# Lead-in loop of the attention pass: projection and chunk-transpose stages spread over several PSUM banks, with matching waits on the tensor engine

A Trainium2 kernel in raw Bass, reviewed for correctness before it was run.

## The reference

~~~python
import numpy as np
import jax
import jax.numpy as jnp
def _softmax(x, axis=-1):
    return jax.nn.softmax(x, axis=axis)
def _gelu(x):
    return jax.nn.gelu(x, approximate=True)
def _silu(x):
    return jax.nn.silu(x)
def _sigmoid(x):
    return jax.nn.sigmoid(x)
def _layernorm(x, axis=-1, eps=1e-05):
    m = jnp.mean(x, axis=axis, keepdims=True)
    v = jnp.var(x, axis=axis, keepdims=True)
    return (x - m) / jnp.sqrt(v + eps)
def _scatter_add(tgt, idx, src, axis=0):
    return tgt.at[idx].add(src)
def _segment_sum(src, seg, n):
    return jax.ops.segment_sum(src, seg, n)
kernel_name = 'mk_macaron_d1_jaxref_r4_2dcbd9'
def setup_inputs(seed: int=0):
    np.random.seed(seed)
    _w = jnp.asarray
    def _L0_attn_setup():
        import jax, jax.numpy as jnp
        import numpy as np
        B, S, E, H, KVH = (2, 256, 512, 16, 4)
        D = E // H
        RATIO = H // KVH
        NEG = -1e+30
        EPS = 1e-08
        LAM_INIT = 0.8 - 0.6 * float(np.exp(-0.3 * 0))
        def _rope(t):
            d2 = t.shape[-1]
            theta = 1.0 / 10000.0 ** (jnp.arange(0, d2, 2, dtype=jnp.float32) / d2)
            ang = jnp.arange(t.shape[1], dtype=jnp.float32)[:, None] * theta[None, :]
            cos = jnp.cos(ang)[None, :, None, :]
            sin = jnp.sin(ang)[None, :, None, :]
            tr = t.reshape(*t.shape[:-1], d2 // 2, 2)
            re, im = (tr[..., 0], tr[..., 1])
            out = jnp.stack([re * cos - im * sin, re * sin + im * cos], axis=-1)
            return out.reshape(t.shape)
        key = jax.random.key(seed)
        ks = jax.random.split(key, 10)
        sc = 0.02
        return {'x': jax.random.normal(ks[0], (B, S, E), jnp.float32), 'Wq': jax.random.normal(ks[1], (E, 2 * H * D), jnp.float32) * sc, 'Wk': jax.random.normal(ks[2], (E, 2 * KVH * D), jnp.float32) * sc, 'Wv': jax.random.normal(ks[3], (E, KVH * D), jnp.float32) * sc, 'Wo': jax.random.normal(ks[4], (E, E), jnp.float32) * sc, 'lq1': jax.random.normal(ks[5], (H, D), jnp.float32) * 0.1, 'lq2': jax.random.normal(ks[6], (H, D), jnp.float32) * 0.1, 'lk1': jax.random.normal(ks[7], (H, D), jnp.float32) * 0.1, 'lk2': jax.random.normal(ks[8], (H, D), jnp.float32) * 0.1, 'rms_w': jnp.ones((D,), jnp.float32)}
    _L0_attn_in = _L0_attn_setup()
    def _L0_ffn_setup():
        import jax, jax.numpy as jnp
        import numpy as np
        NUM_EXPERTS = 16
        C = 1.0
        key = jax.random.key(seed)
        k1, k2, k3 = jax.random.split(key, 3)
        b, s, h = (4, 512, 512)
        return {'x': jax.random.normal(k1, (b, s, h), dtype=jnp.float32), 'router_w': jax.random.normal(k2, (h, NUM_EXPERTS), dtype=jnp.float32) * 0.02, 'router_b': jnp.zeros((NUM_EXPERTS,), dtype=jnp.float32), 'expert_w': jax.random.normal(k3, (h, h), dtype=jnp.float32) * 0.02, 'expert_b': jnp.zeros((h,), dtype=jnp.float32)}
    _L0_ffn_in = _L0_ffn_setup()
    _d = {'L0_attn_x': _L0_attn_in['x'], 'L0_attn_Wq': _L0_attn_in['Wq'], 'L0_attn_Wk': _L0_attn_in['Wk'], 'L0_attn_Wv': _L0_attn_in['Wv'], 'L0_attn_Wo': _L0_attn_in['Wo'], 'L0_attn_lq1': _L0_attn_in['lq1'], 'L0_attn_lq2': _L0_attn_in['lq2'], 'L0_attn_lk1': _L0_attn_in['lk1'], 'L0_attn_lk2': _L0_attn_in['lk2'], 'L0_attn_rms_w': _L0_attn_in['rms_w'], 'L0_ffn_router_w': _L0_ffn_in['router_w'], 'L0_ffn_router_b': _L0_ffn_in['router_b'], 'L0_ffn_expert_w': _L0_ffn_in['expert_w'], 'L0_ffn_expert_b': _L0_ffn_in['expert_b']}
    _x0 = _d['L0_attn_x']
    _d['L0_attn_x'] = jax.random.normal(jax.random.fold_in(jax.random.key(seed), 1), (8, 512, 512), dtype=_x0.dtype)
    del _x0
    return _d
def reference(L0_attn_x, L0_attn_Wq, L0_attn_Wk, L0_attn_Wv, L0_attn_Wo, L0_attn_lq1, L0_attn_lq2, L0_attn_lk1, L0_attn_lk2, L0_attn_rms_w, L0_ffn_router_w, L0_ffn_router_b, L0_ffn_expert_w, L0_ffn_expert_b):
    def _L0_attn_ref(x, Wq, Wk, Wv, Wo, lq1, lq2, lk1, lk2, rms_w):
        import jax, jax.numpy as jnp
        import numpy as np
        B, S, E, H, KVH = (2, 256, 512, 16, 4)
        D = E // H
        RATIO = H // KVH
        NEG = -1e+30
        EPS = 1e-08
        LAM_INIT = 0.8 - 0.6 * float(np.exp(-0.3 * 0))
        def _rope(t):
            d2 = t.shape[-1]
            theta = 1.0 / 10000.0 ** (jnp.arange(0, d2, 2, dtype=jnp.float32) / d2)
            ang = jnp.arange(t.shape[1], dtype=jnp.float32)[:, None] * theta[None, :]
            cos = jnp.cos(ang)[None, :, None, :]
            sin = jnp.sin(ang)[None, :, None, :]
            tr = t.reshape(*t.shape[:-1], d2 // 2, 2)
            re, im = (tr[..., 0], tr[..., 1])
            out = jnp.stack([re * cos - im * sin, re * sin + im * cos], axis=-1)
            return out.reshape(t.shape)
        b, s, _ = x.shape
        q = (x @ Wq).reshape(b, s, H, 2 * D)
        k = (x @ Wk).reshape(b, s, KVH, 2 * D)
        v = (x @ Wv).reshape(b, s, KVH, D)
        q = _rope(q)
        k = _rope(k)
        k = jnp.repeat(k, RATIO, axis=2)
        v = jnp.repeat(v, RATIO, axis=2)
        qd = q.reshape(b, s, H, 2, D)
        kd = k.reshape(b, s, H, 2, D)
        energy = jnp.einsum('bqhad,bkhad->bahqk', qd, kd)
        causal = jnp.triu(jnp.ones((s, s), dtype=bool), 1)
        energy = jnp.where(causal, NEG, energy)
        scores = jax.nn.softmax(energy / np.sqrt(D), axis=-1)
        lam = (jnp.exp(jnp.sum(lq1 * lk1, -1)) - jnp.exp(jnp.sum(lq2 * lk2, -1)) + LAM_INIT)[None, :, None, None]
        diff = scores[:, 0] - lam * scores[:, 1]
        diff = jnp.where(causal, NEG, diff)
        diff = jax.nn.softmax(diff, axis=-1)
        att = jnp.einsum('bhqv,bvhd->bqhd', diff, v)
        att = att * jax.lax.rsqrt(jnp.mean(att * att, axis=-1, keepdims=True) + EPS) * rms_w
        att = att * (1.0 - LAM_INIT)
        return att.reshape(b, s, E) @ Wo
    def _L0_ffn_ref(x, router_w, router_b, expert_w, expert_b):
        import jax, jax.numpy as jnp
        import numpy as np
        NUM_EXPERTS = 16
        C = 1.0
        b, s, h = x.shape
        bs = b * s
        k = min(int(bs * C / NUM_EXPERTS), bs)
        xf = x.reshape(bs, h)
        logits = xf @ router_w + router_b
        S = jax.nn.softmax(logits, axis=-1)
        G, idx = jax.lax.top_k(S.T, k)
        tokens = xf[idx]
        out = jnp.einsum('ekh,hd->ekd', tokens, expert_w) + expert_b
        weighted = G[..., None] * out
        y = jnp.zeros((bs, h), dtype=x.dtype).at[idx.reshape(-1)].add(weighted.reshape(-1, h))
        return y.reshape(b, s, h)
    x = L0_attn_x
    x = x + 0.5 * _L0_ffn_ref(_layernorm(x, axis=-1), L0_ffn_router_w, L0_ffn_router_b, L0_ffn_expert_w, L0_ffn_expert_b)
    x = x + _L0_attn_ref(_layernorm(x, axis=-1), L0_attn_Wq, L0_attn_Wk, L0_attn_Wv, L0_attn_Wo, L0_attn_lq1, L0_attn_lq2, L0_attn_lk1, L0_attn_lk2, L0_attn_rms_w)
    x = x + 0.5 * _L0_ffn_ref(_layernorm(x, axis=-1), L0_ffn_router_w, L0_ffn_router_b, L0_ffn_expert_w, L0_ffn_expert_b)
    return x
_drawn_inputs = setup_inputs
def setup_inputs(seed=0):
    import zlib
    import numpy as np
    out = dict(_drawn_inputs(seed))
    spreads = {'L0_attn_rms_w': (1.0, 0.2), 'L0_ffn_router_b': (0.0, 0.8), 'L0_ffn_expert_b': (0.0, 0.1)}
    factors = {'L0_attn_Wq': 8.0,
     'L0_attn_Wk': 8.0,
     'L0_attn_lq1': 8.0,
     'L0_attn_lq2': 8.0,
     'L0_attn_lk1': 8.0,
     'L0_attn_lk2': 8.0}
    for name, (base, spread) in spreads.items():
        noise = np.random.default_rng([zlib.crc32(name.encode()), seed]).standard_normal(out[name].shape)
        drawn = base * np.exp(spread * noise) if base else spread * noise
        out[name] = jnp.asarray(drawn.astype(out[name].dtype))
    for name, factor in factors.items():
        out[name] = (out[name] * factor).astype(out[name].dtype)
    return out
~~~

## The kernel before

This version passed the check below.

Parts that the change does not touch are left out, as marked.

~~~python
from contextlib import ExitStack
import numpy as np
import concourse.bass as bass
from concourse import mybir
ALU = mybir.AluOpType
ACT = mybir.ActivationFunctionType
F32 = mybir.dt.float32
F16 = mybir.dt.float16
BF16 = mybir.dt.bfloat16
I32 = mybir.dt.int32
X = mybir.AxisListType.X
RMAX = bass.bass_isa.ReduceOp.max
ds = bass.ds
P = 128
B, S, E = 8, 512, 512
H, KVH = 16, 4
D = E // H
NT = B * S // P
TB = S // P
KT = E // P
NX = 16
NSEG = P // NX
CAP = B * S // NX
NQ, NK, NV = 2 * H * D, 2 * KVH * D, KVH * D
NQKV = NQ + NK + NV
PAIR = P * (TB + 1)
AHEAD = TB + 1
BEHIND = TB + 1
STEPS = 8
NC = (NQ + NK) // P
CQ = NQ // P
VR = 3
DV = D + 1
LAM_INIT = 0.8 - 0.6 * float(np.exp(-0.3 * 0))
LN_EPS, RMS_EPS, NEG = 1e-5, 1e-8, -1e30
W_EXP = 14
X_SCALE = 2.0 ** 11
R_SCALE = 2.0 ** -20
A_SCALE = 2.0 ** 13
TOP_BIT = 29
CREDIT = 16
C_ID = 0
C_COS = C_ID + P
C_SIN = C_COS + TB * 2 * D
C_MASK = C_SIN + TB * 2 * D
C_LOW = C_MASK + P
C_SAME = C_LOW + P
C_SEG = C_SAME + P
C_END = C_SEG + NSEG
SC_E, SC_R, SC_Q, SC_O = range(4)
class Signal:
    def __init__(self, sem, credit=CREDIT):
        self.sem, self.credit = sem, credit
    def start(self, eng):
        eng.sem_inc(self.sem, self.credit)
    def wait(self, eng, unit, apart=None):
        if isinstance(unit, tuple):
            eng.wait_ge(self.sem, unit[0] + (unit[1] + 1 + self.credit))
        else:
            eng.wait_ge(self.sem, unit + (1 + self.credit))
        if apart is not None:
            eng.sem_inc(apart, 1)
def run_steps(eng, units, per_turn, stages):
    last = max(lag for lag, _ in stages)
    peeled = max(1, -(-last // per_turn))
# ... lines 66 to 79 left out
class Place:
    def __init__(self, known, K, back, j, step):
        self.known, self.K, self.back, self.j, self.step = known, K, back, j, step
    def _get(self, name, make):
        key = (name, self.back)
        if key not in self.known:
            self.known[key] = make(self.K - 1 if self.back else self.K)
        return self.known[key]
    def units(self, per_pair, plus=0):
        key = ("units", per_pair)
        if key not in self.known:
            self.known[key] = self.K * (STEPS * per_pair)
        return self.known[key], per_pair * self.step + plus
    def heads(self, plus):
        if "heads" not in self.known:
            self.known["heads"] = self.K * (H // KVH)
        return self.known["heads"], plus - (H // KVH if self.back else 0)
    group = property(lambda self: self._get("group", lambda K: K & 3))
    first_head = property(lambda self: self._get("first_head", lambda K: (K & 3) * 4))
    batch_tile = property(lambda self: self._get("batch_tile", lambda K: (K >> 2) * TB))
    parity = property(lambda self: self._get("parity", lambda K: (K >> 2) & 1))
    q_slot = property(lambda self: self._get("q_slot", lambda K: (K & 7) * 8))
    k_slot = property(lambda self: self._get("k_slot", lambda K: (K & 7) * 2))
    v_ring = property(lambda self: self._get("v_ring", lambda K: (K >> 2) % VR))
def run_bodies(eng, attention, side, ahead):
    def body(K, tau, pi, pairs=True, more=True):
        known = {}
        for j in range(STEPS):
            for i in range(3):
                for lag, f in attention[i] if pairs else ():
                    back = j < lag
                    if not isinstance(K, int) or 0 <= K - back < NT:
                        f(Place(known, K, back, (j - lag) % STEPS, j - lag))
                for f in side.get(3 * j + i, ()):
                    f(tau, pi)
                for f in ahead.get(3 * j + i, ()):
                    if tau is not None and more:
                        f(tau + 1)
    for slot in sorted(ahead):
        for f in ahead[slot]:
            f(0)
    with eng.Fori(0, AHEAD) as tau:
        body(0, tau, None, pairs=False)
    body(0, AHEAD, None)
    with eng.Fori(1, BEHIND) as K:
        body(K, K + AHEAD, None)
    with eng.Fori(BEHIND, NT - AHEAD - 1) as K:
        body(K, K + AHEAD, K - BEHIND)
    body(NT - AHEAD - 1, NT - 1, NT - 1 - AHEAD - BEHIND, more=False)
    with eng.Fori(NT - AHEAD, NT) as K:
        body(K, None, K - BEHIND)
    body(NT, None, NT - BEHIND)
    with eng.Fori(NT + 1, NT + BEHIND) as K:
        body(K, None, K - BEHIND, pairs=False)
def program(nc, x, wqkv, wo, we, wr, lams, rms, rb, eb, consts, out, x1_d, x2_d, y2_d):
    top = ExitStack()
    def maker(ctx):
        def sb(name, shape, dt=F32):
            return ctx.enter_context(nc.sbuf_tensor(name, shape, dt))
        def ps(name, shape, dt=F32):
            return ctx.enter_context(nc.psum_tensor(name, shape, dt))
        def sem(name):
            return ctx.enter_context(nc.semaphore(name))
        return sb, ps, sem
    with top:
# ... lines 145 to 167 left out
        cw = sb("cw", [P, NT])
        def three(eng, acc, a_hi, a_lo, b_hi, b_lo, first=True, last=True):
            for k in range(KT):
                eng.matmul(acc, a_hi(k), b_hi(k), start=first and k == 0, stop=False)
# ... lines 172 to 174 left out
        with ExitStack() as ctx:
# ... lines 176 to 200 left out
            def _(sp):
# ... lines 202 to 207 left out
                for i in range(4):
                    sp.dma_start(lam_in[:, i, :], lams[i:i + 1, :].partition_broadcast(P)
                                 if False else lams[i:i + 1, :].broadcast_to([P, H * D])).then_inc(loaded, 16)
                sp.dma_start(rms_s[:, :], rms).then_inc(loaded, 16)
                sp.dma_start(rb_s[:, :], rb.broadcast_to([P, NX])).then_inc(loaded, 16)
# ... lines 213 to 279 left out
        class Norm:
# ... lines 281 to 291 left out
            def start_vector(self, dve):
                for s in (self.bn_done, self.mv_done, self.ve_done, self.xn_done, self.lo_done):
                    s.start(dve)
            def stats(self, dve, u, j):
                j = j % 4
                dve.bn_stats(self.bn[:, j, :], self.xs(j)).then_inc(self.bn_done.sem, 1)
# ... lines 298 to 300 left out
                dve.tensor_scalar(self.ve[:, j, :], self.mv[:, j, 1:2], LN_EPS, None, ALU.add)\
                   .then_inc(self.ve_done.sem, 1)
            def root(self, gp, u, j):
                j = j % 4
                self.ve_done.wait(gp, u)
                self.xn_done.wait(gp, u - 4)
                gp.tensor_tensor(self.rstd[:, j, :], self.ve[:, j, :], half[:, 0:1], ALU.pow)\
                  .then_inc(self.rstd_done.sem, 1)
            def normalise(self, dve, u, j):
                self.rstd_done.wait(dve, u)
                self.xt_done.wait(dve, u - 2)
                dve.tensor_scalar(self.xn[:, j % 2, :], self.xs(j % 4), self.mv[:, j % 4, 0:1], self.rstd[:, j % 4, :],
                                  ALU.subtract, ALU.mult).then_inc(self.xn_done.sem, 1)
            def turn(self, pe, u, j):
# ... lines 315 to 318 left out
                t.then_inc(self.xt_done.sem, 1)
            def high(self, ac, u, j):
                self.xt_done.wait(ac, u)
                ac.activation(self.hi(u, j), self.pt(j % 2), ACT.Copy, scale=X_SCALE).then_inc(self.hi_done.sem, 1)
            def low(self, dve, u, j):
                self.hi_done.wait(dve, u)
                dve.scalar_tensor_tensor(out=self.lo(u, j), in0=self.pt(j % 2), scalar=X_SCALE, in1=self.hi(u, j),
                                         op0=ALU.mult, op1=ALU.subtract).then_inc(self.lo_done.sem, 1)
        class Choice:
            def __init__(self, ctx, tag, bank):
                sb_, _, sem_ = maker(ctx)
                self.bank = bank
# ... lines 331 to 347 left out
            PRE, PER, ITER = 11, 5, TOP_BIT + 1
# ... lines 349 to 421 left out
            def tensor(self, pe, fill=None):
# ... lines 423 to 437 left out
                pe.matmul(self.bank(1)[:, 0:1], self.same, self.cnt[:, 0:1], start=True, stop=True)
                pe.matmul(self.bank(1)[:, 1:2], self.lower, self.cnt[:, 1:2], start=True, stop=True).then_inc(self.t, 1)
                pe.wait_ge(self.v, self.PRE + 1 + self.ITER * self.PER + 8)
                for c in range(TB):
# ... lines 442 to 444 left out
        with ExitStack() as ctx:
# ... lines 446 to 491 left out
            def _(dve):
                norm.start_vector(dve)
                x1_done.start(dve)
                def stats(u, j):
                    dve.wait_ge(xs_in[j], 16 * (u // 4) + 16 if isinstance(u, int) else (u - j) * 4 + 16)
                    norm.stats(dve, u, j)
                run_steps(dve, NT, 4, [(0, stats), (1, lambda u, j: norm.normalise(dve, u, j)),
# ... lines 499 to 503 left out
                def add(u, j):
                    y_out.wait(dve, u)
                    dve.wait_ge(xr_in[j], 16 * (u // 4) + 16 if isinstance(u, int) else (u - j) * 4 + 16)
                    yt = y[:, ds(u, 1), :].rearrange("p a e -> p (a e)")
                    dve.scalar_tensor_tensor(out=yt, in0=yt, scalar=cw[:, ds(u, 1)], in1=xs[:, j, :],
# ... lines 509 to 526 left out
            def _(pe):
# ... lines 528 to 536 left out
                def expert(u, j):
# ... lines 538 to 540 left out
                    three(pe, acc, lambda k: hi_at(u, k), lambda k: lo_at(u, k), lambda k: we_h[:, k, :],
                          lambda k: we_l[:, k, :], first=False).then_inc(expert_done.sem, 1)
                choice.tensor(pe, expert)
                for u in range(choice.ITER, NT):
                    expert(u, u % 2)
        with ExitStack() as ctx:
# ... lines 547 to 555 left out
            rot_t = asq = yb = scratch
            turned = sb2("turned", [P, 2, NC, P], F16)
            qs = sb2("qs", [P, 2 * 2 * H, S], F16)
            ks = sb2("ks", [P, 2 * 2 * KVH, S], F16)
            vs = sb2("vs", [P, VR * TB, KVH, DV])
            att = sb2("att", [P, 2 * TB, H, DV])
            ex = [sb2(f"ex{i}", [P, 2, PAIR]) for i in range(4)]
# ... lines 563 to 565 left out
            nbias = sb2("nbias", [P, 8, 2, 2])
            esum = sb2("esum", [P, 8, 2, 2])
            rsum = sb2("rsum", [P, 8, 2, 2])
            gam = sb2("gam", [P, 8, 2])
            dmax = sb2("dmax", [P, 8, 2])
            dbias = sb2("dbias", [P, 8, 2])
            ast = sb2("ast", [P, 4, H])
            an = sb2("an", [P, E])
            at = sb2("at", [P, 2, E], F16)
            x2 = sb2("x2", [P, E])
            xn2, xt2 = an, at
            bank = ps2("bank", [P, 8, 512])
            prep_bank, post_bank = bank[:, 4, :], bank[:, 5, :]
            prep_pair, post_pair = (b.bitcast(F16).rearrange("p (a n) -> p a n", a=2) for b in (prep_bank, post_bank))
            HEADS, ROWS = slice(0, E), slice(E, 2 * E)
            def sig(name, credit=CREDIT):
                return Signal(sem2(name), credit)
            x_in, st_done, ve_done, rstd_done, xn_done = sem2("x_in"), sig("st_done"), sig("ve_done"), sig(
                "rstd_done"), sig("xn_done")
            hi_done, lo_done, xt_done, xt_out = sig("hi_done"), sig("lo_done"), sig("xt_done"), sig("xt_out")
            rhi_done, rlo_done = sig("rhi_done"), sig("rlo_done")
            proj_done, rope_v, rope_done, v_done = sig("proj_done"), sig("rope_v"), sig("rope_done"), sig("v_done")
            rt_done, turned_out = sig("rt_done"), sig("turned_out")
            stacked_q, stacked_k = sem2("stacked_q"), sem2("stacked_k")
            ones_set = sem2("ones_set")
            e_done, max_done, bias_done, exp_done = sig("e_done"), sig("max_done"), sig("bias_done"), sig("exp_done")
# ... lines 592 to 607 left out
            CHUNKS = ((0, 4), (4, CQ), (CQ, NC))
# ... lines 609 to 625 left out
            def _(sp):
# ... lines 627 to 635 left out
                def stack(u, K):
                    ring, t = (u >> 2) & 1, u & 3
                    if K is not None:
                        e_done.wait(sp, 2 * pair(K, STEPS - 1) + 1)
                    turned_out.wait(sp, u * 3 + 2, apart_s)
                    for dst, order, c0, c1, done in ((qs, (0, 1, 0), 0, CQ, stacked_q),
                                                     (ks, (0, 0, 1), CQ, NC, stacked_k)):
                        to = dst[:, :, :].rearrange("p (r c i) (t s) -> p r c i t s", r=2, i=4, s=P)
                        for j, part in enumerate(order):
                            for i in range(4):
                                sp.dma_start(to[j * D:(j + 1) * D, ds(ring, 1), :, i, ds(t, 1), :]
                                             .rearrange("p r c t s -> p (r c) (t s)"),
                                             turned[i * D:(i + 1) * D, part, c0:c1, :]).then_inc(done, 16)
                def store(u):
                    x2_done.wait(sp, u, apart_s)
# ... lines 651 to 680 left out
            def _(dve):
# ... lines 682 to 731 left out
                def take_head(at):
# ... lines 733 to 738 left out
                    dve.tensor_copy(to[:, ds(at.parity, 1), :, ds(h, 1), :].rearrange("p r t h d -> p (r t) (h d)"),
                                    bank[:, 7, 0:TB * DV].rearrange("p (t d) -> p t d", t=TB)).then_inc(att_out.sem, 1)
                def only(want, f):
                    return lambda tau, pi: f((tau, pi)[want]) if (tau, pi)[want] is not None else None
                def prep(f):
                    return only(0, f)
                def post(f):
                    return only(1, f)
                def stats(u):
                    dve.wait_ge(x_in, u * 16 + 16)
                    dve.bn_stats(bn[:, :], xs[:, :]).then_inc(st_done.sem, 1)
# ... lines 750 to 752 left out
                    dve.tensor_scalar(mv[:, 2:3], mv[:, 1:2], LN_EPS, X_SCALE ** -2, ALU.add, ALU.mult)\
                       .then_inc(ve_done.sem, 1)
                def normalise(u):
                    rstd_done.wait(dve, u)
                    dve.tensor_scalar(xn[:, :], xs[:, :], mv[:, 0:1], mv[:, 3:4], ALU.subtract, ALU.mult)\
                       .then_inc(xn_done.sem, 1)
                def rope(n):
                    width = 512 if n < 2 else NK
                    heads = width // (2 * D)
                    def f(u, pi):
                        if u is None:
                            return
                        t = u & 3
                        if pi is not None:
                            ss_done.wait(dve, pi)
                            dve.wait_ge(y2_st, pi * 16 + 16)
                        src = prep_bank[:, 0:width]
                        proj_done.wait(dve, 3 * u + n)
                        rlo_done.wait(dve, 3 * u + n - 1)
                        cos = cst[:, ds(t * (2 * D) + C_COS, 2 * D)]
                        sin = cst[:, ds(t * (2 * D) + C_SIN, 2 * D)]
                        dve.tensor_tensor(rot[:, 0:width].rearrange("p (h f) -> p h f", h=heads),
                                          src.rearrange("p (h f) -> p h f", h=heads),
                                          cos.unsqueeze(1).broadcast_to([P, heads, 2 * D]), ALU.mult)
                        s4 = src.rearrange("p (h a r f) -> p h a r f", h=heads, a=2, r=2)
                        o4 = rot_t[:, 0:width].rearrange("p (h a r f) -> p h a r f", h=heads, a=2, r=2)
                        n4 = sin.rearrange("p (a r f) -> p a r f", a=2, r=2)
                        for r in range(2):
                            for a in range(2):
                                ins = dve.tensor_tensor(
                                    o4[:, :, a, r, :], s4[:, :, a, 1 - r, :],
                                    n4[:, a, r, :].unsqueeze(1).broadcast_to([P, heads, D // 2]), ALU.mult)
                        ins.then_inc(rope_v.sem, 1)
                    return f
                def head_sums(u):
# ... lines 788 to 819 left out
                    dve.tensor_scalar(xn2[:, :], x2[:, :], mv2[:, 0:1], mv2[:, 3:4], ALU.subtract, ALU.mult)\
                       .then_inc(xn2_done.sem, 1)
                def take_logits(u):
                    route_done.wait(dve, u)
                    dve.tensor_copy(logits[:, ds(u, 1), :].rearrange("p a n -> p (a n)"), post_bank[:, 0:NX])\
                       .then_inc(lg_out.sem, 1)
                run_bodies(dve,
                           [[(0, row_max(1)), (0, row_max(0)), (0, row_bias)],
                            [(4, diff_bias), (3, difference(0))],
                            [(8, take_head), (1, inv_sums), (1, gamma), (3, difference(1))]],
                           {1: [post(head_sums)], 3: [post(head_norm)], 6: [rope(0)], 11: [rope(1), post(add)],
                            12: [post(normalise2)], 16: [rope(2)], 19: [post(take_logits)]},
                           {18: [stats], 19: [normalise]})
            @blk.gpsimd
            def _(gp):
                for s in (rstd_done, rstd2_done, rope_done, masked, scaled, shifted, sq_done, ri_done, lo_done,
                          rlo_done, al_done, lo2_done):
                    s.start(gp)
                def mask(at):
                    j = at.j
                    gam_done.wait(gp, at.units(1), apart_p)
                    both = ex[j % 4][:, 0, :].rearrange("p (k n) -> p k n", n=P)
                    both = both[:, tiles(j)[0]::tiles(j)[1] + 1, :]
                    gp.affine_select(out=both, in_=both, compare_op=ALU.is_ge, fill=NEG, base=0,
                                     pattern=[[0, 2], [-1, P]], channel_multiplier=1).then_inc(masked.sem, 1)
# ... lines 845 to 850 left out
                def shift(at):
                    j = at.j
                    dbias_done.wait(gp, at.units(1), apart_p)
                    for i in range(2):
                        lo, hi = span(j, i)
                        gp.tensor_scalar(df[j % 4][:, lo:hi], df[j % 4][:, lo:hi], rsum[:, j, i, 0:1],
                                         dbias[:, j, i:i + 1], ALU.mult, ALU.add).then_inc(shifted.sem, 1)
                def prep(f):
                    return lambda tau, pi: f(tau) if tau is not None else None
                def post(f):
                    return lambda tau, pi: f(pi) if pi is not None else None
                def root(u):
                    ve_done.wait(gp, u)
                    xn_done.wait(gp, u - 1)
# ... lines 865 to 869 left out
                def rope_add(n):
                    width = 512 if n < 2 else NK
                    def f(u):
                        rope_v.wait(gp, 3 * u + n)
                        dst = rot[:, 0:width]
                        gp.tensor_tensor(dst, dst, rot_t[:, 0:width], ALU.add).then_inc(rope_done.sem, 1)
                    return f
                def low(u):
                    hi_done.wait(gp, u)
                    gp.tensor_tensor(split[:, 1, ROWS], xn[:, :], split[:, 0, ROWS], ALU.subtract)\
# ... lines 880 to 896 left out
                def square(tau, u):
# ... lines 898 to 900 left out
                    gp.wait_ge(y2_st, u * 16 + 16)
                    rope_done.wait(gp, 3 * (tau if tau is not None else NT) - 1)
                    raw = att[:, ds(u & 7, 1), :, 0:D].rearrange("p a h d -> p (a h) d")
                    gp.tensor_tensor(asq[:, :].rearrange("p (h d) -> p h d", h=H), raw, raw, ALU.mult)\
                      .then_inc(sq_done.sem, 1)
                def head_root(u):
                    de_done.wait(gp, u)
                    an_done.wait(gp, u - 1)
                    gp.tensor_tensor(ast[:, 3, :], ast[:, 2, :], half[:, :], ALU.pow).then_inc(ri_done.sem, 1)
                run_bodies(gp, [[(5, shift)], [(2, mask), (2, scale)], []],
                           {0: [square], 2: [post(head_root)], 5: [post(low_heads)], 7: [prep(rope_add(0))],
                            9: [prep(rope_low(0))], 11: [prep(rope_add(1)), post(root2)], 13: [prep(rope_low(1))],
                            15: [post(low2)], 16: [prep(rope_add(2))], 18: [prep(rope_low(2))]},
                           {19: [root], 22: [low]})
            @blk.scalar
            def _(ac):
                for s in (hi_done, xt_out, rhi_done, v_done, turned_out, exp_done, prob_done, ah_done, at_out, hi2_done,
                          xt2_out, y_out):
                    s.start(ac)
                reg = ac.alloc_register("energy_scale")
                ac.reg_load(reg, esc[0:1, SC_Q:SC_Q + 1].bitcast(I32))
                ac.wait_ge(ones_set, 1)
                def exps(i):
                    def f(at):
                        j = at.j
                        if i == 1:
# ... lines 927 to 933 left out
                def probs(i):
                    def f(at):
                        j = at.j
                        dt_done.wait(ac, at.units(2, i))
                        lo, hi = span(j, i)
                        ac.activation(pr[j % 2][:, lo:hi], bank[:, 6, 0:hi - lo], ACT.Exp).then_inc(prob_done.sem, 1)
                    return f
                def prep(f):
                    return lambda tau, pi: f(tau) if tau is not None else None
                def post(f):
                    return lambda tau, pi: f(pi) if pi is not None else None
                def high(tau):
                    xn_done.wait(ac, tau)
                    rt_done.wait(ac, 3 * tau - 2)
                    ac.copy(split[:, 0, ROWS], xn[:, :]).then_inc(hi_done.sem, 1)
                def rope_high(n):
                    width = 512 if n < 2 else NK
                    def f(tau, pi):
# ... lines 952 to 957 left out
                        if n == 0 and pi is not None:
                            ant_done.wait(ac, pi)
                            xt2_done.wait(ac, pi - 1)
                        ac.copy(split[:, 0, n * 512:n * 512 + width], rot[:, 0:width]).then_inc(rhi_done.sem, 1)
                    return f
                def high_heads(tau, pi):
                    if pi is None:
                        return
                    an_done.wait(ac, pi)
                    rt_done.wait(ac, 3 * (tau if tau is not None else NT) - 3)
                    xt2_done.wait(ac, pi - 1)
                    ac.copy(split[:, 0, HEADS], an[:, :]).then_inc(ah_done.sem, 1)
                def high2(tau, pi):
# ... lines 971 to 973 left out
                    ant_done.wait(ac, pi)
                    if tau is not None:
                        rt_done.wait(ac, 3 * tau)
                    ac.copy(split[:, 0, HEADS], xn2[:, :]).then_inc(hi2_done.sem, 1)
                def take_x(u):
                    xt_done.wait(ac, u)
                    proj_done.wait(ac, 3 * u - 1)
                    ac.copy(xt[:, :, :], prep_pair).then_inc(xt_out.sem, 1)
                def take_heads(u):
                    ant_done.wait(ac, u)
                    y_done.wait(ac, u - 1)
                    ac.copy(at[:, :, :], post_pair).then_inc(at_out.sem, 1)
                def take_x2(u):
                    xt2_done.wait(ac, u)
                    o_done.wait(ac, u)
                    ac.copy(xt2[:, :, :], post_pair).then_inc(xt2_out.sem, 1)
                def take_chunks(n):
                    c0, c1 = CHUNKS[n]
                    def f(u):
                        rt_done.wait(ac, 3 * u + n)
                        ac.wait_ge(stacked_k if c0 >= CQ else stacked_q, u * 192 + 16)
                        ac.copy(turned[:, :, c0:c1, :],
                                prep_pair[:, :, 0:(c1 - c0) * P].rearrange("p a (c s) -> p a c s", s=P))\
                          .then_inc(turned_out.sem, 1)
                    return f
                def values(u):
                    proj_done.wait(ac, 3 * u + 2)
                    rope_v.wait(ac, 3 * u + 2)
                    av_done.wait(ac, (u - 7) * STEPS)
                    ac.activation(vs[:, ds(u % (VR * TB), 1), :, 0:D].rearrange("p a g d -> p (a g) d"),
                                  prep_bank[:, NK:NK + NV].rearrange("p (g d) -> p g d", g=KVH),
                                  ACT.Copy, scale=inv[:, SC_Q:SC_Q + 1]).then_inc(v_done.sem, 1)
                def take_y(tau, u):
                    if u is None:
                        return
                    y_done.wait(ac, u)
                    ss_done.wait(ac, u)
                    if tau is not None:
                        rope_done.wait(ac, 3 * tau + 2)
                    ac.wait_ge(y2_st, u * 16 + 16)
                    ac.copy(yb[:, :], post_bank).then_inc(y_out.sem, 1)
                run_bodies(ac, [[(7, probs(1)), (0, exps(1)), (0, exps(0))], [(6, probs(0))], []],
                           {2: [prep(take_x)], 4: [high_heads], 7: [post(take_heads)], 9: [rope_high(0)],
                            12: [rope_high(1)], 13: [prep(take_chunks(0))], 14: [high2], 16: [prep(values)],
                            17: [rope_high(2), post(take_x2)], 19: [prep(take_chunks(1))], 22: [take_y],
                            23: [prep(take_chunks(2))]},
                           {21: [high]})
            @blk.tensor
            def _(pe):
                for s in (xt_done, xt2_done, proj_done, rt_done, e_done, dt_done, av_done, ant_done, o_done,
                          route_done, y_done):
                    s.start(pe)
                def energies(i):
                    def f(at):
                        j = at.j
                        if j == 0 and i == 1:
                            for s in (stacked_q, stacked_k):
                                pe.wait_ge(s, (at.batch_tile + TB) * 192 + 16)
                        if i == 1:
# ... lines 1033 to 1035 left out
                        for a in range(2):
# ... lines 1037 to 1039 left out
                            pe.matmul(out_e, q.rearrange("p a n -> p (a n)"), k.rearrange("p a n -> p (a n)"),
                                      start=True, stop=True)
                            mm = pe.matmul(out_e[:, n - P:n], ident_b[:, :], mask_b[:, :], start=False,
                                           stop=True, skip_group_check=True)
                        mm.then_inc(e_done.sem, 1)
                    return f
                def turn_diff(i):
                    def f(at):
# ... lines 1048 to 1051 left out
                        for k in range((hi - lo) // P):
                            tr = pe.transpose(bank[:, 6, k * P:(k + 1) * P],
                                              df[j % 4][:, lo + k * P:lo + (k + 1) * P], ident)
                        tr.then_inc(dt_done.sem, 1)
                    return f
                def weigh(at):
# ... lines 1058 to 1060 left out
                    if j == 0:
                        v_done.wait(pe, at.batch_tile + (TB - 1))
                    if j % 2 == 0:
                        att_out.wait(pe, at.heads(j // 2 - 1))
                    ring = vs[:, :, :, :].rearrange("p (r t) g d -> p r t g d", t=TB)
                    for i in range(2):
                        t, (lo, _) = tiles(j)[i], span(j, i)
                        for k in range(t + 1):
                            val = ring[:, ds(at.v_ring, 1), k, ds(at.group, 1), :].rearrange("p r g d -> p (r g d)")
                            mm = pe.matmul(bank[:, 7, t * DV:(t + 1) * DV],
                                           pr[j % 2][:, lo + k * P:lo + (k + 1) * P], val,
                                           start=(k == 0), stop=(k == t))
                    mm.then_inc(av_done.sem, 1)
                def prep(f):
                    return lambda tau, pi: f(tau) if tau is not None else None
                def post(f):
                    return lambda tau, pi: f(pi) if pi is not None else None
                def turn(pair_, cols, done):
                    for a in range(2):
                        for k in range(KT):
                            tr = pe.transpose(pair_[:, a, k * P:(k + 1) * P],
                                              split[:, a, cols.start + k * P:cols.start + (k + 1) * P], ident_h[:, :])
                    tr.then_inc(done.sem, 1)
                def parts(turned_, w_h, w_l, c0, c1):
                    return (lambda k: turned_[:, 0, k * P:(k + 1) * P], lambda k: turned_[:, 1, k * P:(k + 1) * P],
                            lambda k: w_h[:, k, c0:c1], lambda k: w_l[:, k, c0:c1])
                def turn_x(u):
                    turned_out.wait(pe, 3 * u - 1)
                    lo_done.wait(pe, u)
                    turn(prep_pair, ROWS, xt_done)
                def project(n):
                    width = 512 if n < 2 else NK + NV
                    def f(u):
                        xt_out.wait(pe, u)
                        if n > 0:
                            rope_v.wait(pe, 3 * u + n - 1)
                        if n == 2:
                            turned_out.wait(pe, 3 * u)
                        three(pe, prep_bank[:, 0:width], *parts(xt, wqkv_h, wqkv_l, n * 512, n * 512 + width))\
                            .then_inc(proj_done.sem, 1)
                    return f
                def turn_chunks(n):
                    c0, c1 = CHUNKS[n]
                    def f(u):
                        if n == 0:
                            rope_v.wait(pe, 3 * u + 1)
                        elif n == 1:
                            rope_v.wait(pe, 3 * u + 2)
                            v_done.wait(pe, u)
                        else:
                            turned_out.wait(pe, 3 * u + n - 1)
                        rlo_done.wait(pe, 3 * u + n)
                        for a in range(2):
                            for c in range(c0, c1):
                                tr = pe.transpose(prep_pair[:, a, (c - c0) * P:(c - c0 + 1) * P],
                                                  split[:, a, c * P:(c + 1) * P], ident_h[:, :])
                        tr.then_inc(rt_done.sem, 1)
                    return f
                def turn_heads(u):
                    y_out.wait(pe, u - 1)
                    al_done.wait(pe, u)
                    turn(post_pair, HEADS, ant_done)
                def product_o(u):
                    at_out.wait(pe, u)
                    three(pe, post_bank, *parts(at, wo_h, wo_l, 0, E)).then_inc(o_done.sem, 1)
                def turn_x2(u):
                    x2_done.wait(pe, u)
                    lo2_done.wait(pe, u)
                    turn(post_pair, HEADS, xt2_done)
                def route(u):
                    xt2_out.wait(pe, u)
                    three(pe, post_bank[:, 0:NX], *parts(xt2, wr_h, wr_l, 0, NX)).then_inc(route_done.sem, 1)
                def expert(u):
                    lg_out.wait(pe, u)
                    pe.matmul(post_bank, ones_b[:, :], bias_b[:, :], start=True, stop=False)
                    three(pe, post_bank, *parts(xt2, we_h, we_l, 0, E), first=False).then_inc(y_done.sem, 1)
                run_bodies(pe, [[(0, energies(1)), (0, energies(0)), (7, turn_diff(1))], [(8, weigh), (6, turn_diff(0))],
                                []],
                           {1: [prep(turn_x)], 3: [prep(project(0))], 6: [post(turn_heads)],
                            9: [prep(project(1)), post(product_o)], 12: [prep(turn_chunks(0))], 14: [prep(project(2))],
                            16: [post(turn_x2)], 18: [prep(turn_chunks(1)), post(route)], 20: [post(expert)],
                            21: [prep(turn_chunks(2))]}, {})
        with ExitStack() as ctx:
            sb3, ps3, sem3 = maker(ctx)
            x2a = sb3("c_x2", [P, NT, E])
            y2a = sb3("c_y2", [P, NT, E])
            cb = [ps3(f"ccb{i}", [P, E]) for i in range(2)]
            got = [sem3(f"got{i}") for i in range(8)]
            sent = sem3("sent")
            sum_done = Signal(sem3("sum_done"))
            choice2 = Choice(ctx, "d_", lambda i: cb[i][:, :])
            G = NT // 8
            out_g = out.rearrange("b (t p) e -> b p t e", p=P)
            blk = ctx.enter_context(nc.Block())
# ... lines 1155 to 1198 left out
def kernel(**inputs):
# ... lines 1200 to 1205 left out
    laid = {
# ... lines 1207 to 1213 left out
        "rms": np.tile(a["attn_rms_w"], P // D).reshape(P, 1),
# ... lines 1215 to 1219 left out
    for name, v in laid.items():
        arrays[f"in_{name}"] = np.ascontiguousarray(v)
        args.append(nc.dram_tensor(f"in_{name}", v.shape, mybir.dt.from_np(v.dtype), kind="ExternalInput").ap())
    args.append(nc.dram_tensor("out_0_dram", (B, S, E), F32, kind="ExternalOutput").ap())
    for name in ("x1_dram", "x2_dram", "y2_dram"):
        args.append(nc.dram_tensor(name, (B, S, E), F32, kind="Internal").ap())
# ... lines 1226 to 1229 left out
~~~

## The change

While the pipeline fills, no attention pairs and no output stages run, so PSUM banks 0 to 3 and the post bank stand idle. The change lets the three projections and the three chunk transposes of a tile use a bank each during those first `AHEAD` trips, instead of passing one after another through bank 4. A build-time flag `spread` selects the banks and replaces the tensor engine's waits with ones that guard each bank separately. From `body(0, AHEAD, None)` onward the single-bank scheme is used as before.

~~~diff
--- before.py
+++ after.py
@@ -100,9 +100,9 @@
     parity = property(lambda self: self._get("parity", lambda K: (K >> 2) & 1))
     q_slot = property(lambda self: self._get("q_slot", lambda K: (K & 7) * 8))
     k_slot = property(lambda self: self._get("k_slot", lambda K: (K & 7) * 2))
     v_ring = property(lambda self: self._get("v_ring", lambda K: (K >> 2) % VR))
-def run_bodies(eng, attention, side, ahead):
+def run_bodies(eng, attention, side, ahead, spread):
     def body(K, tau, pi, pairs=True, more=True):
         known = {}
         for j in range(STEPS):
             for i in range(3):
@@ -117,10 +117,12 @@
                         f(tau + 1)
     for slot in sorted(ahead):
         for f in ahead[slot]:
             f(0)
+    spread[0] = True
     with eng.Fori(0, AHEAD) as tau:
         body(0, tau, None, pairs=False)
+    spread[0] = False
     body(0, AHEAD, None)
     with eng.Fori(1, BEHIND) as K:
         body(K, K + AHEAD, None)
     with eng.Fori(BEHIND, NT - AHEAD - 1) as K:
@@ -574,10 +576,16 @@
             at = sb2("at", [P, 2, E], F16)
             x2 = sb2("x2", [P, E])
             xn2, xt2 = an, at
             bank = ps2("bank", [P, 8, 512])
-            prep_bank, post_bank = bank[:, 4, :], bank[:, 5, :]
-            prep_pair, post_pair = (b.bitcast(F16).rearrange("p (a n) -> p a n", a=2) for b in (prep_bank, post_bank))
+            post_bank = bank[:, 5, :]
+            prep_pair, post_pair = (bank[:, i, :].bitcast(F16).rearrange("p (a n) -> p a n", a=2) for i in (4, 5))
+            spread = [False]
+            def project_bank(n):
+                return bank[:, (4, 5, 0)[n] if spread[0] else 4, :]
+            def chunk_pair(n):
+                at = 1 + n if spread[0] else 4
+                return bank[:, at, :].bitcast(F16).rearrange("p (a n) -> p a n", a=2)
             HEADS, ROWS = slice(0, E), slice(E, 2 * E)
             def sig(name, credit=CREDIT):
                 return Signal(sem2(name), credit)
             x_in, st_done, ve_done, rstd_done, xn_done = sem2("x_in"), sig("st_done"), sig("ve_done"), sig(
@@ -765,9 +773,9 @@
                         t = u & 3
                         if pi is not None:
                             ss_done.wait(dve, pi)
                             dve.wait_ge(y2_st, pi * 16 + 16)
-                        src = prep_bank[:, 0:width]
+                        src = project_bank(n)[:, 0:width]
                         proj_done.wait(dve, 3 * u + n)
                         rlo_done.wait(dve, 3 * u + n - 1)
                         cos = cst[:, ds(t * (2 * D) + C_COS, 2 * D)]
                         sin = cst[:, ds(t * (2 * D) + C_SIN, 2 * D)]
@@ -828,9 +836,9 @@
                             [(4, diff_bias), (3, difference(0))],
                             [(8, take_head), (1, inv_sums), (1, gamma), (3, difference(1))]],
                            {1: [post(head_sums)], 3: [post(head_norm)], 6: [rope(0)], 11: [rope(1), post(add)],
                             12: [post(normalise2)], 16: [rope(2)], 19: [post(take_logits)]},
-                           {18: [stats], 19: [normalise]})
+                           {18: [stats], 19: [normalise]}, spread)
             @blk.gpsimd
             def _(gp):
                 for s in (rstd_done, rstd2_done, rope_done, masked, scaled, shifted, sq_done, ri_done, lo_done,
                           rlo_done, al_done, lo2_done):
@@ -910,9 +918,9 @@
                 run_bodies(gp, [[(5, shift)], [(2, mask), (2, scale)], []],
                            {0: [square], 2: [post(head_root)], 5: [post(low_heads)], 7: [prep(rope_add(0))],
                             9: [prep(rope_low(0))], 11: [prep(rope_add(1)), post(root2)], 13: [prep(rope_low(1))],
                             15: [post(low2)], 16: [prep(rope_add(2))], 18: [prep(rope_low(2))]},
-                           {19: [root], 22: [low]})
+                           {19: [root], 22: [low]}, spread)
             @blk.scalar
             def _(ac):
                 for s in (hi_done, xt_out, rhi_done, v_done, turned_out, exp_done, prob_done, ah_done, at_out, hi2_done,
                           xt2_out, y_out):
@@ -992,17 +1000,17 @@
                     def f(u):
                         rt_done.wait(ac, 3 * u + n)
                         ac.wait_ge(stacked_k if c0 >= CQ else stacked_q, u * 192 + 16)
                         ac.copy(turned[:, :, c0:c1, :],
-                                prep_pair[:, :, 0:(c1 - c0) * P].rearrange("p a (c s) -> p a c s", s=P))\
+                                chunk_pair(n)[:, :, 0:(c1 - c0) * P].rearrange("p a (c s) -> p a c s", s=P))\
                           .then_inc(turned_out.sem, 1)
                     return f
                 def values(u):
                     proj_done.wait(ac, 3 * u + 2)
                     rope_v.wait(ac, 3 * u + 2)
                     av_done.wait(ac, (u - 7) * STEPS)
                     ac.activation(vs[:, ds(u % (VR * TB), 1), :, 0:D].rearrange("p a g d -> p (a g) d"),
-                                  prep_bank[:, NK:NK + NV].rearrange("p (g d) -> p g d", g=KVH),
+                                  project_bank(2)[:, NK:NK + NV].rearrange("p (g d) -> p g d", g=KVH),
                                   ACT.Copy, scale=inv[:, SC_Q:SC_Q + 1]).then_inc(v_done.sem, 1)
                 def take_y(tau, u):
                     if u is None:
                         return
@@ -1016,9 +1024,9 @@
                            {2: [prep(take_x)], 4: [high_heads], 7: [post(take_heads)], 9: [rope_high(0)],
                             12: [rope_high(1)], 13: [prep(take_chunks(0))], 14: [high2], 16: [prep(values)],
                             17: [rope_high(2), post(take_x2)], 19: [prep(take_chunks(1))], 22: [take_y],
                             23: [prep(take_chunks(2))]},
-                           {21: [high]})
+                           {21: [high]}, spread)
             @blk.tensor
             def _(pe):
                 for s in (xt_done, xt2_done, proj_done, rt_done, e_done, dt_done, av_done, ant_done, o_done,
                           route_done, y_done):
@@ -1084,26 +1092,33 @@
                 def parts(turned_, w_h, w_l, c0, c1):
                     return (lambda k: turned_[:, 0, k * P:(k + 1) * P], lambda k: turned_[:, 1, k * P:(k + 1) * P],
                             lambda k: w_h[:, k, c0:c1], lambda k: w_l[:, k, c0:c1])
                 def turn_x(u):
-                    turned_out.wait(pe, 3 * u - 1)
+                    if spread[0]:
+                        rope_v.wait(pe, 3 * u - 3)
+                    else:
+                        turned_out.wait(pe, 3 * u - 1)
                     lo_done.wait(pe, u)
                     turn(prep_pair, ROWS, xt_done)
                 def project(n):
                     width = 512 if n < 2 else NK + NV
                     def f(u):
                         xt_out.wait(pe, u)
-                        if n > 0:
+                        if spread[0] and n == 2:
+                            v_done.wait(pe, u - 1)
+                        elif n > 0 and not spread[0]:
                             rope_v.wait(pe, 3 * u + n - 1)
-                        if n == 2:
+                        if n == 2 and not spread[0]:
                             turned_out.wait(pe, 3 * u)
-                        three(pe, prep_bank[:, 0:width], *parts(xt, wqkv_h, wqkv_l, n * 512, n * 512 + width))\
+                        three(pe, project_bank(n)[:, 0:width], *parts(xt, wqkv_h, wqkv_l, n * 512, n * 512 + width))\
                             .then_inc(proj_done.sem, 1)
                     return f
                 def turn_chunks(n):
                     c0, c1 = CHUNKS[n]
                     def f(u):
-                        if n == 0:
+                        if spread[0]:
+                            turned_out.wait(pe, 3 * u + n - 3)
+                        elif n == 0:
                             rope_v.wait(pe, 3 * u + 1)
                         elif n == 1:
                             rope_v.wait(pe, 3 * u + 2)
                             v_done.wait(pe, u)
@@ -1111,9 +1126,9 @@
                             turned_out.wait(pe, 3 * u + n - 1)
                         rlo_done.wait(pe, 3 * u + n)
                         for a in range(2):
                             for c in range(c0, c1):
-                                tr = pe.transpose(prep_pair[:, a, (c - c0) * P:(c - c0 + 1) * P],
+                                tr = pe.transpose(chunk_pair(n)[:, a, (c - c0) * P:(c - c0 + 1) * P],
                                                   split[:, a, c * P:(c + 1) * P], ident_h[:, :])
                         tr.then_inc(rt_done.sem, 1)
                     return f
                 def turn_heads(u):
@@ -1138,9 +1153,9 @@
                                 []],
                            {1: [prep(turn_x)], 3: [prep(project(0))], 6: [post(turn_heads)],
                             9: [prep(project(1)), post(product_o)], 12: [prep(turn_chunks(0))], 14: [prep(project(2))],
                             16: [post(turn_x2)], 18: [prep(turn_chunks(1)), post(route)], 20: [post(expert)],
-                            21: [prep(turn_chunks(2))]}, {})
+                            21: [prep(turn_chunks(2))]}, {}, spread)
         with ExitStack() as ctx:
             sb3, ps3, sem3 = maker(ctx)
             x2a = sb3("c_x2", [P, NT, E])
             y2a = sb3("c_y2", [P, NT, E])
~~~

## The check

The check is the build for the chip, then a run in the instruction-level simulator with its race detector on. The run must end, and the outputs must be finite and agree with the reference within bounds. The ways it can end:

A. it passes
B. a data race: two accesses to the same memory (SBUF, PSUM or DRAM) that nothing orders, a PSUM bank conflict among them
C. a semaphore race: a wait that different increments can meet, or an increment or clear that is not ordered with a wait and can change what the wait sees
D. deadlock or hang: instructions wait on each other for ever, whether the build finds the cycle, the simulator stops, or the run times out
E. NaN or inf turns up in an output or on the way
F. wrong values: finite, but they differ from the reference by more than the check allows
G. a read of memory that was never written or still holds another tile's data, or an access out of bounds
H. the build refuses the kernel: no space, an operand or instruction that the hardware rules do not allow, or a check of the builder such as low-precision accumulation
I. the chip stops the program with an error

## The review, before the run

The flag is Python state. `run_bodies` sets it around `with eng.Fori(0, AHEAD) as tau`, and every engine receives the same list. Each closure reads it when traced, so all engines agree on the banks. Tiles 0 to 4 are spread; tile 5 onward is not.

**Inside the spread loop**
- Bank 4: `turn_x(u)` waits `rope_v.wait(pe, 3 * u - 3)`, which is rope(0) of u-1, the last reader. `take_x(u-1)` is covered by the `xt_out` wait in `project(0)`. Safe.
- Bank 5: `project(1)` has no bank wait of its own. However, `turn_chunks(1)` of u-1 waited `rlo_done` 3(u-1)+1, which follows rope(1) of u-1. Safe.
- Bank 0: `project(2)` waits `v_done.wait(pe, u - 1)`. `values` itself waits `rope_v` 3u+2, so both readers are covered. Safe.
- Banks 1 to 3: `turned_out.wait(pe, 3 * u + n - 3)` is `take_chunks(n)` of u-1. Safe.
- `split` reuse: `rope_high(n)` of u follows `take_chunks` of u-1 on ScalarE, which waited `rt_done`. `high` still waits `rt_done` 3·tau-2.
- `xt` is guarded by `proj_done` 3u-1, `rot` by `rlo_done`, and `turned` by the stacked semaphores; these are unchanged.
- Credit: the lowest unit in the new waits is -3, a threshold of 14 against an initial 16. No wait cycle appears.
- Shapes: four chunks × 128 × two parts of F16 fill one bank. `project(2)` needs 384 fp32 columns. Both fit.
- Numerics and matmul start flags do not change.

**Leaving the loop**
- Bank 4: tile 5's `turn_x` waits `turned_out` unit 14, so it is safe.
- Bank 5: the first post work comes at K = 5, and the tensor engine has already waited `rlo_done` 13 for tile 4. Safe.
- Banks 0 to 3 pass to the energies, and this is the place to trust least.

In `body(0, AHEAD, None)`, attention functions run before side functions. After `turn_chunks(2)` of tile 4, the tensor engine therefore issues `energies(1)` and `energies(0)` for K = 0, j = 0. Only then does it reach `turn_x(5)` in slot 1, whose wait on `turned_out` 14 would have covered all of tile 4's chunks.

Visible waits before those energies:
- `pe.wait_ge(s, (at.batch_tile + TB) * 192 + 16)` is 784 for K = 0. Each tile adds 12 × 16 = 192 to each semaphore, so 784 means tiles 0 to 3 are stacked. Tile 4 is not included.
- The hidden wait under `if i == 1` should concern reuse of the energy banks by the previous step. At K = 0 the starting credit would satisfy it.
- `turn_chunks(2)` of tile 4 waited `turned_out` 11, which is tile 3. It also waited `rlo_done` 14, which follows `rope_high(2)` of tile 4 on ScalarE.

ScalarE's order for tile 4 is `take_chunks(0)` in slot 13, `values` in 16, `rope_high(2)` in 17, `take_chunks(1)` in 19, `high(5)` in 21 and `take_chunks(2)` in 23. The `rlo_done` wait therefore closes banks 0 and 1. It does not close bank 2, read by `take_chunks(1)`, or bank 3, read by `take_chunks(2)`.

Bank 3 is also late in time. `high(5)` waits on normalise(5), which needs root(5), and root(5) comes after `rope_low(2)` on GpSimd. `take_chunks(2)` sits behind all of that, while the tensor engine needs only `rope_low(2)` and the stacked counts.

Banks 4 to 7 have other owners, so energies live in banks 0 to 3. Step j = 0 covers five 128-column blocks for two values of `a`, which is 1280 fp32 columns. That exceeds two 512-column banks, so at least one of banks 2 and 3 is written under any layout.

The result is a tensor-engine write and a ScalarE read of one bank with nothing between them. The Trainium skill's PSUM page describes that as a bank collision, and tile 4's K chunks, or some of its Q chunks, could also be overwritten before the copy. The race detector should report it before any output comparison.

Chances: A 7%, B 84%, C 2%, D 2%, E 1%, F 2%, G 1%, H 1%, I 0%.

Forecast: B.

## The result

The version failed with a data race.

~~~text
PsumBankConflict: PSUM bank conflict (core 0): PE WRITE(bank) and the earlier Activation READ(bank) both use PSUM bank 2, partitions 0-31, and nothing orders them: the earlier instruction is Activation instruction #110 and engine PE is only synchronized with Activation instructions through #109. Two engines may not access one 2048-byte PSUM bank within the same 32-partition quadrant at the same time, reads included and whether or not their bytes overlap (here partitions 0-127 on Activation and 0-127 on PE): the bank is one single-ported RAM per partition and the hardware does not arbitrate. On trn2 the NEFF runs to completion and NRT reports TRAINIUM_NC_ERROR_TYPE_PSUM_COLLISION (NRT_EXEC_COMPLETED_WITH_ERR, code 1004), a colliding read can return corrupted data and a colliding Activation or DVE write is mostly dropped; measured for every pairing of a PE write, an Activation read or write and a DVE read or write in one block, clean across quadrants and across banks. Order the two with a semaphore wait, or put them on different banks. (neuron-cc's scheduler fences such pairs, in a pass concourse does not run; Tile serializes the accesses to each PSUM bank.)
Prior Instruction I-4995 : ACT TensorCopy wait:S[stacked_q]>=R[Activation_tmp_4966] out=[dt.float16@turned_set+512:[[2560, 128], [1280, 2], [1, 512]]] in=[dt.float16@bank_set+2048:[[8192, 128], [1, 1024]]]  update:S[turned_out]++1
Current Instruction I-6013 :  PE Matmult out=[dt.float32@bank_set+1024:[[4096, 128], [1, 128]]] in=[dt.float16@ks_set:[[8192, 96], [1, 128]], dt.float16@qs_set:[[32768, 96], [1, 128]]] start_tensor_calc=True stop_tensor_calc=True tile_size=(128, 128) tile_position=(0, 0) 
~~~

## The repair

A later version passed the same check. Against the failing version:

~~~diff
--- before.py
+++ after.py
@@ -1029,18 +1029,20 @@
             @blk.tensor
             def _(pe):
                 for s in (xt_done, xt2_done, proj_done, rt_done, e_done, dt_done, av_done, ant_done, o_done,
                           route_done, y_done):
                     s.start(pe)
                 def energies(i):
                     def f(at):
                         j = at.j
                         if j == 0 and i == 1:
+                            if isinstance(at.K, int) and at.K == 0:
+                                turned_out.wait(pe, 3 * AHEAD - 1)
                             for s in (stacked_q, stacked_k):
                                 pe.wait_ge(s, (at.batch_tile + TB) * 192 + 16)
                         if i == 1:
                             exp_done.wait(pe, at.units(4, 1 - 4))
                         t = tiles(j)[i]
                         n = P * (t + 1)
                         for a in range(2):
                             q = qs[0:K3, ds(at.q_slot + (2 * (j // 2) + a), 1), t * P:n]
                             k = ks[0:K3, ds(at.k_slot + a, 1), 0:n]
~~~

## Why

**The two instructions.** The prior instruction reads `bank_set+2048` as float16, which is byte 4096 of a partition, the start of bank 2. It writes `turned_set+512`, and 512 is chunk 4 times 128 columns. `CHUNKS[1]` is `(4, CQ)`, so this is `take_chunks(1)` reading `chunk_pair(1)`. Only `at = 1 + n if spread[0] else 4` puts that copy in bank 2, so it comes from the lead-in loop.

The current instruction writes `bank_set+1024` in float32, also byte 4096. It multiplies `qs` by `ks` over 128 columns with no offset in either, which is `energies` with K = 0, a = 0 and t = 0. The step is j = 0. At j = 1 the tensor engine would already have passed `turn_x(5)` in slot 1, which waits on `turned_out` unit 3·5 − 1 = 14.

**Why nothing ordered them.** Before the change every chunk copy read bank 4, and `energies` needed no order against those copies. The change moved the copies to banks 1 to 3. Inside the loop it guarded each bank against its next loop use with `turned_out.wait(pe, 3 * u + n - 3)`. The first user after the loop, `energies`, was left as it was.

In `body(0, AHEAD, None)` the attention functions of j = 0, i = 0 run before any side slot. The tensor engine therefore goes from `turn_chunks(2)` of tile 4 straight to `energies(1)` and `energies(0)`. By then it has met these waits:
- `turned_out` unit 12 + 2 − 3 = 11, which is the last copy of tile 3.
- `rlo_done` unit 14, which follows `rope_high(2)` of tile 4 on ScalarE.
- `stacked_q` and `stacked_k` at (0 + 4) · 192 + 16 = 784, which is tiles 0 to 3. Each tile gives 12 DMAs of 16.
- `exp_done.wait(pe, at.units(4, 1 - 4))`, a threshold of −3 + 17 = 14, already met by the starting credit of 16.

On ScalarE the copy `take_chunks(1)` (slot 19) comes directly after `rope_high(2)` (slot 17). This fits the message, which finds the tensor engine synchronized through #109 while the reader is #110. The waits cover all earlier tiles, so the unordered reader is tile 4's copy.

**The repair.** `turned_out.wait(pe, 3 * AHEAD - 1)` waits for unit 14, a count of 31: the credit of 16 plus 15 copies. Those are all the chunk copies of tiles 0 to 4. It stands in `energies` at j = 0, i = 1, the first attention function in the list, so it precedes every energy matmul.

The test `isinstance(at.K, int) and at.K == 0` limits it to the single hand-over. The lead-in loop also passes K = 0, but with `pairs=False`. The wait puts the write behind the read, so it cures the fault and does not merely quiet the detector. It is the same wait that `turn_x(5)` makes slightly later. The repair has no other lines.

**Not settled.** The run stopped at bank 2. `take_chunks(2)` of tile 4 reads bank 3 and was just as unordered, but it is not shown whether `energies` of j = 0 writes bank 3. The full bank layout of `energies`, and which of its two calls raised the message, are not shown either. It is also not shown whether the two accesses overlapped in time.

## On a chip

It could do harm: the Trainium skill's PSUM page says that a tensor-engine write and a ScalarE read of one bank and quadrant at the same time raise a collision (status 1004) and that the colliding read mostly returns wrong data. From the code, if the matmul ran wholly before the copy, it would overwrite part of tile 4's transposed Q chunks without any collision. No chip run is shown, so how often either would happen is open.

## The review in hindsight

The review was right about the letter, the place and the mechanism. The deciding step was to leave the loop and follow one engine's order: "In `body(0, AHEAD, None)`, attention functions run before side functions." That put the energies ahead of `turn_x(5)`, whose wait would have covered the copies.

It then put numbers to the waits it could see: 784 as tiles 0 to 3, `turned_out` 11 as tile 3, and `rlo_done` 14 as reaching only `rope_high(2)`. Its conclusion that banks 0 and 1 are closed while bank 2 is not agrees with the message's #109 and #110.

The energies' bank layout was left out, and the review argued by size: 1280 columns cannot fit in two banks. That was enough to name bank 2 or bank 3. Its guess that the omitted wait in `energies` is met by the starting credit is borne out by the `exp_done` line printed in the repair.

## What to carry to other kernels

When a lead-in phase borrows PSUM banks that a later phase owns, check the hand-over as well as reuse within the phase. Take the owner's first write to each borrowed bank, list every wait its engine has made by then, and see whether they cover the borrower's last access to that bank on every engine that touched it. A per-bank wait that looks one trip back says nothing about the last trip, and a wait in a later slot of the same body comes too late.
